# A change to a kernel

A Trainium2 kernel in raw Bass. Each change is traced through the code before it is run; then its result is given, and at the end why.

## The inputs

From the reference program:

~~~python
kernel_name = 'mk_pixart_seq_d2_seqx_r4_8d52cf'
~~~

The reference program's inputs, by name, type and shape:

~~~text
x: float32 [2, 1024, 256]
ctx_1024: float32 [2, 154, 256]
cond_1024: float32 [2, 256]
L0_xcond_Wq: float32 [256, 256]
L0_xcond_bq: float32 [256]
L0_xcond_Wkv: float32 [256, 512]
L0_xcond_bkv: float32 [512]
L0_xcond_Wp: float32 [256, 256]
L0_xcond_bp: float32 [256]
L0_xcond_Wss_q: float32 [256, 512]
L0_xcond_bss_q: float32 [512]
L0_xcond_Wss_kv: float32 [256, 512]
L0_xcond_bss_kv: float32 [512]
L1_xcond_ln_gamma: float32 [256]
L1_xcond_ln_beta: float32 [256]
L1_xcond_Wq: float32 [256, 256]
L1_xcond_Wk: float32 [256, 256]
L1_xcond_Wv: float32 [256, 256]
L1_xcond_router_W: float32 [768, 3]
L1_xcond_router_b: float32 [3]
L1_xcond_e_w1: float32 [3, 768, 512]
L1_xcond_e_b1: float32 [3, 512]
L1_xcond_e_w2: float32 [3, 512, 256]
L1_xcond_e_b2: float32 [3, 256]
L1_xcond_gate_w1: float32 [768, 256]
L1_xcond_gate_b1: float32 [256]
L1_xcond_gate_w2: float32 [256, 256]
L1_xcond_gate_b2: float32 [256]
L1_xcond_out_w: float32 [256, 256]
L1_xcond_out_b: float32 [256]
~~~

## The kernel

This version passes the check below. Parts that the changes do not touch are left out, as marked.

~~~python
from contextlib import ExitStack
import numpy as np
import concourse.bass as bass
from concourse import mybir
F32 = mybir.dt.float32
F32R = mybir.dt.float32r
I32 = mybir.dt.int32
ALU = mybir.AluOpType
ACT = mybir.ActivationFunctionType
AXX = mybir.AxisListType.X
P = 128
B, LQ, D = 2, 1024, 256
LK = 154
NH, DH = 16, 16
KC = D // P
CT = 512
NC = B * LQ // CT
CPB = NC // B
TJ = CT // P
GH = 4
NG = NH // GH
NU = NG + 1
GR = NC * NG
KP = 160
KT = LK - P
E, RH = 3, 512
# ... lines 27 to 29 left out
W1N = M1 * P
SC1 = LK + E
EPS = 1e-5
TAIL3 = 96
# ... lines 34 to 50 left out
def build(nc, dram, out):
    ctx = ExitStack()
    with ctx:
        def sem(name):
            return ctx.enter_context(nc.semaphore(name))
        def sb(name, shape, dt=F32, where=ctx):
            return where.enter_context(nc.sbuf_tensor(name, list(shape), dt))
        pair = ctx.enter_context(nc.psum_tensor("pair", [P, 2, 512], F32))
        bank = [ctx.enter_context(nc.psum_tensor(f"bank{i}", [P, 512], F32)) for i in range(6)]
        B_S, B_P, B_ST, B_U, B_TOK = [pair[:, i, :] for i in range(2)], bank[0:2], bank[2:4], bank[4], bank[5]
# ... lines 61 to 67 stand in the diff
        negI = sb("negI", (P, P), F32R)
        w1h = sb("w1h", (P, KC, W1N), F32R)
        w1l = sb("w1l", (P, KC, W1N), F32R)
        pre0 = ExitStack()
# ... lines 72 to 77 left out
        b2 = sb("b2", (P, E, D))
# ... lines 79 to 93 left out
        pk = sb("pk", (P, KC, B, KP), F32, ops)
        outb = sb("outb_sb", (P, D), F32, ops)
        ops.close()
        w1_ = ExitStack()
# ... lines 98 to 112 stand in the diff
        wql = sb("wql", (P, KC, NG, P), F32R, l0)
        ssc = sb("ssc", (P, 8, B), F32, l0)
        vmain = sb("vmain", (P, B, NH, 32), F32, l0)
        vtail = sb("vtail", (P, B, NG, P), F32, l0)
        lnt = sb("lnt", (P, 2, D), F32, l0)
        xh = sb("xh", (P, KC, CT), F32R, l0)
        xl = sb("xl", (P, KC, CT), F32R, l0)
        xf = sb("xf", (P, KC, CT), F32, l0)
        nm = sb("nm", (P, 2, TJ, P), F32R, l0)
# ... lines 122 to 129 left out
        kg = sb("kg", (P, NG, B, LK), F32R, pre)
        pre.close()
        qh = sb("qh", (P, 2, CT), F32R, l0)
        ql = sb("ql", (P, 2, CT), F32R, l0)
        z = sb("z", (P, 2, D), F32, l0)
        zt = sb("zt", (P, 2, KC, P), F32, l0)
        pt = sb("pt", (P, GH + 1, CT), F32, l0)
        u = sb("u", (P, NU, CT), F32, l0)
        csilu = sb("csilu", (P, KC, B), F32, l0)
# ... lines 139 to 158 stand in the diff
        nmx = sb("nmx", (P, 2), F32, l1)
        sme = sb("sme", (P, 2), F32, l1)
        rec = sb("rec", (P, 2), F32, l1)
        lg = sb("lg", (P, TJ, E), F32, l1)
        lw = sb("lw", (P, TJ, E), F32, l1)
# ... lines 164 to 170 stand in the diff
        ld_x = [sem(f"ld_x{c}") for c in range(NC)]
        NW1 = W1N // 256
        PE_PIECES = [("w1a", i) for i in range(4)] + [("ew2T", i) for i in range(3)]
        ld_a, ld_b = [sem(f"ld_piece{i}") for i in range(7)], [sem(f"ld_w1n{i}") for i in range(NW1)]
        stored = sem("stored")
        silu_d, ss_mm, ss_r = sem("silu_done"), sem("ss_mm"), sem("ss_ready")
        zeroed, neg_r, wq_r = sem("zeroed"), sem("neg_ready"), sem("wq_split")
        cl_r, cl_t, xkv_r, x4_r, ones_r = sem("ctx_ln"), sem("ctx_t"), sem("xkv_ready"), sem("xkv4_ready"), sem("ones_ready")
        k_mm, kh_r, kg_r, v_mm, v_r, ka_r, kb_r = sem("k_mm"), sem("kh_ready"), sem("kg_ready"), sem("v_mm"), sem("v_ready"), sem("ka_ready"), sem("kb_ready")
        prep_mm, prep_r, w1_r = sem("prep_mm"), sem("prep_ready"), sem("w1_split")
        ln_r, ln_t, xf_r, xh_r, xl_r = sem("ln_ready"), sem("ln_taken"), sem("xf_ready"), sem("xh_ready"), sem("xl_ready")
        pj_d, qh_r, ql_r = sem("proj_done"), sem("qh_ready"), sem("ql_ready")
        s1_d, mx_d, nm_d = sem("rowscores_done"), sem("max_done"), sem("shift_added")
        st_d, ex_d, av_d, u_r = sem("keyscores_done"), sem("exp_done"), sem("av_done"), sem("u_ready")
        uz_d, z_r, zt_d, zt_r = sem("uz_done"), sem("z_ready"), sem("zt_done"), sem("zt_ready")
        wp_d, xb_r, x1_r = sem("wp_done"), sem("xb_ready"), sem("x1_ready")
# ... lines 187 to 193 stand in the diff
        OPS = [("pk", 0), ("pk", 1), ("kq", 0), ("kq", 1), ("v", 0), ("v", 1), ("mr", 0), ("mr", 1), ("b2", 0), ("b2", 1), ("cr",)]
        PREP = OPS + [("anchor", i) for i in range(4)] + [("w2", i, hf) for i in range(3) for hf in range(2)]
        PI = {t: n for n, t in enumerate(PREP)}
        def tile_steps(n):
            return ("uz", n), ("zt", n), ("wp", n)
        def l0_steps():
            yield ("proj", 0)
            for q in range(TJ):
                yield ("rows", 0, q)
            yield ("proj", 1)
            yield ("shift", 0)
            prep = 0
            for g in range(GR):
# ... lines 207 to 220 stand in the diff
                        prep += 1
                yield ("keys", g, 0)
                if n < GR:
                    yield ("rows", n, 0)
                yield ("keys", g, 1)
                yield from fill[0]
                yield ("keys", g, 2)
                if n < GR:
                    yield ("rows", n, 1)
# ... lines 230 to 236 left out
                if n < GR:
                    yield ("rows", n, 3)
                yield from fill[4]
                if m < GR:
                    yield ("proj", m)
                if n < GR:
                    yield ("shift", n)
                yield ("av", g)
# ... lines 245 to 250 stand in the diff
            n = TJ * c
            yield (("ln_stats", c),)
            yield (("ln", c, 0),)
# ... lines 254 to 260 stand in the diff
                if j > 0:
                    group += (("wtr", n + j - 1),)
                if j < TJ:
                    group += (("weights", n + j),)
                if j + 1 < TJ:
                    group += (("score", n + j + 1),)
# ... lines 267 to 279 stand in the diff
                take = front1(c + 1) if c + 1 < NC else iter(())
                experts = iter([("expert", c, e, j) for e in (0, 1) for j in range(TJ)])
                for i, m in enumerate(HORD):
                    yield ("hidden", c, m)
                    if 2 <= i < 6:
                        yield ("gate", TJ * c + i - 2)
                    if i < 4:
                        if c:
                            yield ("expert", c - 1, 2, i)
                    elif i >= 6:
                        yield next(experts)
                    yield from next(take, ())
            for j in range(TJ):
                yield ("expert", NC - 1, 2, j)
# ... lines 294 to 298 left out
        def walk(steps, parts):
            for s in steps:
                if s[0] in parts:
                    parts[s[0]](*s[1:])
        block = ctx.enter_context(nc.Block())
        @block.sync
        def _(sp):
            def load(dst, name):
                sp.dma_start(dst, dram[name]).then_inc(ld[name], 16)
            load(wss[:], "wss")
            load(small[:], "small")
            load(wk[:], "wk")
            load(wv[:], "wv")
            load(bv[:], "bv")
            load(wp[:], "wp")
            for c in range(1, NC):
                sp.dma_start(x[:, TJ * c:TJ * c + TJ, :], dram["x"][:, TJ * c:TJ * c + TJ, :]).then_inc(ld_x[c], 16)
            for n, (name, i) in enumerate(PE_PIECES):
                if n:
                    pname, pi = PE_PIECES[n - 1]
                    sp.wait_ge(prep_mm, 1 + PI[("anchor", pi) if pname == "w1a" else ("w2", pi, 1)])
                w = min(512, SHAPES[name][2] - 512 * i)
                sp.dma_start(stage[0][:, :, 0:w], dram[name][:, :, 512 * i:512 * i + w]).then_inc(ld_a[n], 16)
            sp.wait_ge(prep_r, len(OPS))
            load(w1e[:], "w1e")
            sp.wait_ge(x1_r, TJ * NC)
            load(gw2[:], "gw2")
            load(gb2[:], "gb2")
            for c in range(NC):
                sp.wait_ge(o_r, TJ * c + TJ)
                sp.dma_start(out[:, TJ * c:TJ * c + TJ, :], x[:, TJ * c:TJ * c + TJ, :]).then_inc(stored, 16)
            sp.wait_ge(stored, 16 * NC)
        @block.gpsimd
        def _(pool):
            count = [0]
            def link(ins):
                count[0] += 1
# ... lines 336 to 348 stand in the diff
                r = slice(32 * j, 32 * j + 32)
                for dst, o, w in ((P * j, 0, P), (P * GH + 32 * j, P, KT)):
                    g_.tensor_scalar(kb[r, :, :, dst:dst + w].rearrange("p b g n -> p g b n"), kh[r, :, :, o:o + w],
                                     small[r, SM["m0"][0]:SM["m0"][1]], small[r, SM["m16"][0]:SM["m16"][1]],
                                     ALU.mult, ALU.add).then_inc(kb_r, 1)
                    pool.wait_ge(kb_r, 2 * j + (1 if w == P else 2))
            for j in range(GH):
# ... lines 356 to 358 left out
            g_.tensor_copy(kq[:, :, :, LK:SC1], sm("rwn", 0, KC * E).rearrange("p (k e) -> p k e", k=KC)
                           .unsqueeze(2).broadcast_to([P, KC, B, E])).then_inc(ones_r, 1)
            pool.wait_ge(ones_r, 1)
            def xb(c, half):
                if (c, half) == (0, 0):
                    pool.wait_ge(ld["bp"], 16)
                for j in (2 * half, 2 * half + 1):
                    n = TJ * c + j
                    pool.wait_ge(ln_r, n + 1)
                    g_.tensor_tensor(x[:, n, :], x[:, n, :], bp[:], ALU.add).then_inc(xb_r, 1)
            def piece(i):
                o = slice(256 * i, 256 * i + 256)
                pool.wait_ge(ld_b[i], 16)
                g_.tensor_copy(w1h[:, :, o], stage[1][:]).then_inc(w1_r, 1)
                pool.wait_ge(w1_r, 2 * i + 1)
                g_.tensor_tensor(w1l[:, :, o], stage[1][:], w1h[:, :, o], ALU.subtract).then_inc(w1_r, 1)
# ... lines 375 to 377 left out
            def av(g):
                if g < NW1:
                    piece(g)
            pool.dma_start(stage[1][:], dram["w1n"][:, :, 0:256]).then_inc(ld_b[0], 16)
# ... lines 382 to 403 stand in the diff
                n = TJ * c + j
                pool.wait_ge(y_r, TJ * (E * c + e) + j + 1)
                pool.wait_ge(th_r, n + 1)
# ... lines 407 to 414 stand in the diff
                act.dma_start(dst, dram[name]).then_inc(ld[name], 16)
            load(ctxt[:], "ctx")
            act.dma_start(x[:, 0:TJ, :], dram["x"][:, 0:TJ, :]).then_inc(ld_x[0], 16)
            load(ident[:], "ident")
            load(wq[:], "wq")
            load(bp[:], "bp")
            load(ctxT[:], "ctxT")
            load(pw[:, 0], "pwqT")
# ... lines 423 to 436 left out
            def xt(c, half):
                b = c // CPB
                act.wait_ge(ln_t, 2 * c + half + 1)
                if c:
                    act.wait_ge(xl_r, 2 * (c - 1) + half + 1)
                o = 2 * P * half
                for k in range(KC):
                    A(xf[:, k, o:o + 2 * P], B_TOK[:, 2 * P * k:2 * P * k + 2 * P], ACT.Identity, bias=ssc[:, 2 + k, b:b + 1],
                      scale=ssc[:, k, b:b + 1]).then_inc(xf_r, 1)
            xt(0, 0)
            xt(0, 1)
            for gi in range(NG):
                act.wait_ge(k_mm, gi + 1)
                A(kh[:, gi], K_BANK[gi][:, 0:B * KP].rearrange("p (b n) -> p b n", b=B), ACT.Identity,
                  bias=sm("bk", gi)).then_inc(kh_r, 1)
            act.wait_ge(ld["wq"], 16)
            A(wqh[:], wq[:], ACT.Copy).then_inc(wq_r, 1)
            def proj(g):
                act.wait_ge(pj_d, g + 1)
                if g >= 2:
                    act.wait_ge(st_d, (GH + 1) * (g - 1))
                A(qh[:, g % 2, :], B_P[g % 2][:, :], ACT.Identity, bias=sm("bq", g % NG)).then_inc(qh_r, 1)
            def keys(g, k):
                n = (GH + 1) * g + k
                act.wait_ge(st_d, n + 1)
                if k == 0 and g:
                    act.wait_ge(av_d, g)
# ... lines 464 to 466 left out
            def av(g):
                c = g // NG
                act.wait_ge(av_d, g + 1)
                if g >= NU:
                    act.wait_ge(uz_d, TJ * ((g - NU) // NG + 1))
                A(u[:, g % NU, :], B_U[:, :], ACT.Copy).then_inc(u_r, 1)
            def ztr(n):
                act.wait_ge(zt_d, n + 1)
# ... lines 475 to 486 stand in the diff
                    A(mt[32:64, 1, o], src[32:64, 0:w], ACT.Copy).then_inc(m_h, 1)
                    A(mt[0:32, 1, o], src[32:64, 0:w], ACT.Copy).then_inc(m_h, 1)
                else:
                    A(mh[:, b, o], src[:, 0:w], ACT.Copy).then_inc(m_h, 1)
            def nxf_(c):
# ... lines 492 to 494 left out
                for k in range(KC):
                    if c:
                        act.wait_ge(nl_r, KC * (c - 1) + k + 1)
                    A(nxf[:, k, :], feat(c)[k], ACT.Identity, bias=sm("beta", k), scale=sm("gamma", k)).then_inc(nf_r, 1)
            def score(n):
                act.wait_ge(nm1_r, n + 1)
                if n >= 2:
                    act.wait_ge(lg_r, n - 1)
                A(pe_[:, n % 2, :], B_SC[:, 0:LK], ACT.Exp, bias=nmx[:, n % 2:n % 2 + 1],
# ... lines 504 to 509 stand in the diff
                A(wt[:, c % 2, :], feat(c)[1][0:TAIL3, :], ACT.Copy).then_inc(wh_r, 1)
                act.wait_ge(le_r, 2 * c + 1)
                A(le[:], lg[:], ACT.Exp).then_inc(le_r, 1)
            def hidden(c, m):
                n = M1 * c + HORD.index(m)
                act.wait_ge(h_mm, n + 1)
                q = E * c + m // 4
# ... lines 517 to 519 left out
                elif q >= 2:
                    act.wait_ge(y_mm, TJ * (q - 1))
                A(hid_buf(c, m), B_H[n % 2][:, :], ACT.Silu, bias=ab1[:, m, c // CPB:c // CPB + 1]).then_inc(h_r, 1)
            def gate(n):
                act.wait_ge(gz_r, n + 1)
# ... lines 525 to 531 stand in the diff
            V = nc.vector
            count = [0]
            def link(ins):
                count[0] += 1
                ins.then_inc(dch, 1)
                dve.wait_ge(dch, count[0])
            def stats(tiles):
                for t, src in tiles:
# ... lines 540 to 558 left out
            def norm(c, half):
                for j in (2 * half, 2 * half + 1):
                    n = TJ * c + j
                    if n >= 2:
                        dve.wait_ge(ln_t, 2 * c + half)
                    normalised(lnt[:, j % 2, :], j, x[:, n, :]).then_inc(ln_r, 1)
            def xsplit(c, half):
                o = slice(2 * P * half, 2 * P * half + 2 * P)
                dve.wait_ge(xf_r, KC * (2 * c + half + 1))
                if c:
                    dve.wait_ge(pj_d, NG * c)
                V.tensor_copy(xh[:, :, o], xf[:, :, o]).then_inc(xh_r, 1)
                dve.wait_ge(xh_r, 2 * c + half + 1)
                V.tensor_tensor(xl[:, :, o], xf[:, :, o], xh[:, :, o], ALU.subtract).then_inc(xl_r, 1)
# ... lines 573 to 583 left out
            for i in range(0, 8, 2):
                ins = V.scalar_tensor_tensor(ssc[:, i:i + 2, :], B_U[:, B * i:B * (i + 2)].rearrange("p (m b) -> p m b", b=B),
# ... lines 586 to 591 left out
            V.tensor_scalar(negI[:], ident[:], -1.0, None, ALU.mult).then_inc(neg_r, 1)
# ... lines 593 to 597 left out
            for gi in range(NG):
                dve.wait_ge(kh_r, gi + 1)
                link(V.tensor_scalar(kg[:, gi], kh[:, gi, :, 0:LK], sm("m1"), None, ALU.mult))
                V.scalar_tensor_tensor(kg[:, gi], K_BANK[gi][:, 0:B * KP].rearrange("p (b n) -> p b n", b=B)[:, :, 0:LK],
                                       sm("bk", gi), kg[:, gi], ALU.add, ALU.subtract).then_inc(kg_r, 1)
            dve.wait_ge(kg_r, NG)
            xsplit(0, 1)
            dve.wait_ge(wq_r, 1)
            V.tensor_tensor(wql[:], wq[:], wqh[:], ALU.subtract).then_inc(wq_r, 1)
            dve.wait_ge(zeroed, 1)
            for j in range(GH):
                r = slice(32 * j, 32 * j + 32)
                for dst, o, w in ((LK * j, 0, LK), (LK * GH + 32 * j, P, KT)):
# ... lines 611 to 617 stand in the diff
                dve.wait_ge(v_mm, n + 1)
                if not tail:
                    V.tensor_tensor(vmain[:, b, :, 0:DH], src[:, 0:D].rearrange("p (h d) -> p h d", h=NH),
                                    bv[:].rearrange("p (h d) -> p h d", h=NH), ALU.add).then_inc(v_r, 1)
                else:
                    link(V.tensor_tensor(vtf[:], src[:, 0:D], bv[:], ALU.add))
                    for j in range(GH):
                        r = slice(32 * j, 32 * j + 32)
                        ins = V.tensor_scalar(vtail[r, b, :, 32 * j:32 * j + DH],
                                              vtf[r, :].rearrange("p (g j d) -> p g j d", g=NG, j=GH)[:, :, j, :],
                                              small[r, SM["m26"][0]:SM["m26"][1]], None, ALU.mult)
                    ins.then_inc(v_r, 1)
                    dve.wait_ge(v_r, n + 1)
            def chunk_stats(c, half):
                if half == 0:
                    dve.wait_ge(ld_x[c], 16)
# ... lines 634 to 644 stand in the diff
                if g >= 2:
                    dve.wait_ge(nm_d, g - 1)
                V.tensor_reduce(nm[:, g % 2, q, :].rearrange("p (h w) -> p h w", w=32)[:, :, DH:DH + 1],
                                pair[:, :, 0:2 * LK].rearrange("p s (a n) -> p s a n", a=2), AXX, ALU.max).then_inc(mx_d, 1)
            def shift(g):
                dve.wait_ge(nm_d, g + 1)
                dve.wait_ge(qh_r, g + 1)
                if g >= 2:
                    dve.wait_ge(st_d, (GH + 1) * (g - 1))
                V.scalar_tensor_tensor(ql[:, g % 2, :], B_P[g % 2][:, :], sm("bq", g % NG), qh[:, g % 2, :],
                                       ALU.add, ALU.subtract).then_inc(ql_r, 1)
            def uz(n):
# ... lines 657 to 661 left out
                V.tensor_tensor(z[:, n % 2, :].rearrange("p (h d) -> p h d", h=NH), heads[:, :, 0:DH],
                                rz[:].unsqueeze(2).broadcast_to([P, NH, DH]), ALU.mult).then_inc(z_r, 1)
            def wproj(n):
                dve.wait_ge(wp_d, n + 1)
                dve.wait_ge(xb_r, n + 1)
                V.tensor_tensor(x[:, n, :], B_TOK[:, 0:D], x[:, n, :], ALU.add).then_inc(x1_r, 1)
            def prep(n):
                t = PREP[n]
                dve.wait_ge(prep_mm, n + 1)
                src = B_TOK
                if t[0] == "anchor":
                    m0 = 4 * t[1]
                    w = min(4, M1 - m0)
                    ins = V.tensor_tensor(ab1[:, m0:m0 + w, :], src[:, 0:B * w].rearrange("p (m b) -> p m b", m=w),
# ... lines 676 to 688 left out
                elif t[0] == "mr":
                    ins = V.tensor_copy(mr[:, t[1]], src[:, 0:E * LK].rearrange("p (e n) -> p e n", e=E))
                elif t[0] == "b2":
                    w = 2 - t[1]
                    dve.wait_ge(ld["outb"], 16)
                    ins = V.tensor_tensor(b2[:, 2 * t[1]:2 * t[1] + w, :], src[:, 0:w * D].rearrange("p (e n) -> p e n", e=w),
                                          outb[:].unsqueeze(1).broadcast_to([P, w, D]), ALU.add)
                else:
# ... lines 697 to 709 stand in the diff
                    V.tensor_tensor(mt[32:64, 0, o], src[0:32, 0:w], mt[0:32, 0, o], ALU.subtract)
                    ins = V.tensor_tensor(mt[32:64, 1, o], src[32:64, 0:w], mt[32:64, 1, o], ALU.subtract)
                else:
                    ins = V.tensor_tensor(ml[:, b, o], src[:, 0:w], mh[:, b, o], ALU.subtract)
                ins.then_inc(m_l, 1)
            def ln_stats(c):
                dve.wait_ge(x1_r, TJ * (c + 1))
                stats([(j, x[:, TJ * c + j, :]) for j in range(TJ)])
# ... lines 718 to 724 stand in the diff
                    if n >= 2:
                        dve.wait_ge(l_t, n - 1)
                    normalised(lnt1[:, n % 2, :], j, x[:, n, :]).then_inc(l_r, 1)
            def nxsplit(c):
                for k in range(KC):
# ... lines 730 to 738 stand in the diff
                if j == 0 and n:
                    dve.wait_ge(le_r, 2 * (n // TJ))
                link(V.tensor_copy(lg[:, j, :], B_SC[:, LK:SC1]))
                V.tensor_reduce(nmx[:, n % 2:n % 2 + 1], B_SC[:, 0:LK], AXX, ALU.max, negate=True).then_inc(nm1_r, 1)
            def weights(n):
                j, b, i = n % TJ, n // TJ // CPB, n % 2
                dve.wait_ge(e1_d, n + 1)
                link(V.reciprocal(rec[:, i:i + 1], sme[:, i:i + 1]))
# ... lines 747 to 749 left out
                V.tensor_scalar(pn3[:, i, :, 0:KT], pe_[:, i, P:LK].unsqueeze(1).broadcast_to([P, 3, KT]),
                                rec[:, i:i + 1], None, ALU.mult).then_inc(pn_r, 1)
# ... lines 752 to 756 left out
                ins.then_inc(lg_r, 1)
            def router(c):
                b = c // CPB
                dve.wait_ge(wh_r, 2 * c + 1)
                V.tensor_tensor(wl[:, c % 2, :], feat(c)[0][:, :], wh[:, c % 2, :], ALU.subtract).then_inc(w_r, 1)
                dve.wait_ge(wh_r, 2 * c + 2)
                V.tensor_tensor(wt[64:96, c % 2, :], feat(c)[1][64:96, :], wt[64:96, c % 2, :], ALU.subtract).then_inc(w_r, 1)
                dve.wait_ge(lg_r, TJ * (c + 1))
                link(V.tensor_tensor(lg[:], lg[:], lw[:], ALU.add))
                link(V.tensor_tensor(lg[:], lg[:], cr[:, b, :].unsqueeze(1).broadcast_to([P, TJ, E]), ALU.add))
                link(V.tensor_reduce(lx[:], lg[:], AXX, ALU.max))
                V.tensor_tensor(lg[:], lg[:], lx[:].unsqueeze(2).broadcast_to([P, TJ, E]), ALU.subtract).then_inc(le_r, 1)
# ... lines 769 to 776 stand in the diff
                if n == 0:
                    dve.wait_ge(ld["gb2"], 16)
                dve.wait_ge(g_mm, n + 1)
                if n >= 2:
                    dve.wait_ge(th_r, n - 1)
# ... lines 782 to 799 stand in the diff
            mm = nc.tensor.matmul
            def same(column):
                return column.broadcast_to([P, P])
            def passes(dst, terms, first=True, last=True, free=False):
                for i, (a, b_) in enumerate(terms):
                    ins = mm(dst, a, b_, start=first and i == 0, stop=last and i == len(terms) - 1,
# ... lines 806 to 820 left out
            def take_tok(freed, value):
                if tok[0] is not None:
                    pe.wait_ge(tok[0], tok[1])
                tok[0], tok[1] = freed, value
            def xt(c, half):
                take_tok(xf_r, KC * (2 * c + half + 1))
                for j in (2 * half, 2 * half + 1):
                    pe.wait_ge(ln_r, TJ * c + j + 1)
                    for k in range(KC):
                        ins = nc.tensor.transpose(B_TOK[:, 2 * P * k + P * (j % 2):2 * P * k + P * (j % 2) + P],
                                                  lnt[:, j % 2, P * k:P * k + P], ident[:])
                ins.then_inc(ln_t, 1)
# ... lines 833 to 844 left out
            for n in range(2 * B):
                b, tail = n % B, n // B
# ... lines 847 to 850 left out
            def proj(g):
                c, gi = divmod(g, NG)
# ... lines 853 to 863 left out
                passes(B_P[g % 2][:, :], terms, last=False, free=True).then_inc(pj_d, 1)
            def rows(g, q):
                c, gi = divmod(g, NG)
# ... lines 867 to 877 left out
            def shift(g):
# ... lines 879 to 883 left out
                ins.then_inc(nm_d, 1)
            def keys(g, k):
                c, gi = divmod(g, NG)
# ... lines 887 to 890 left out
                if n == 0:
                    pe.wait_ge(kb_r, 2 * GH)
# ... lines 893 to 900 left out
            def av(g):
                c, gi = divmod(g, NG)
# ... lines 903 to 908 left out
                for j in range(GH):
                    pe.wait_ge(ex_d, (GH + 1) * g + j + 1)
                    mm(B_U[32 * j:32 * j + 32, :], vmain[:, b, GH * gi + j, :], pt[:, j, :], start=True, stop=False,
                       skip_group_check=True)
                pe.wait_ge(ex_d, (GH + 1) * (g + 1))
                mm(B_U[:, :], vtail[:, b, gi, :], pt[:, GH, :], start=False, stop=True,
                   skip_group_check=True).then_inc(av_d, 1)
            def uz(n):
                c, j = divmod(n, TJ)
                pe.wait_ge(u_r, NG * (c + 1))
# ... lines 919 to 922 left out
            def ztr(n):
# ... lines 924 to 927 left out
            def wproj(n):
                if n == 0:
                    pe.wait_ge(ld["wp"], 16)
                take_tok(x1_r, n + 1)
                passes(B_TOK[:, 0:D], [(zt[:, n % 2, k, :], wp[:, k, :]) for k in range(KC)]).then_inc(wp_d, 1)
            def prep(n):
                t = PREP[n]
                if n:
                    pe.wait_ge(prep_r, n)
# ... lines 937 to 961 left out
                elif t[0] == "mr":
                    for e in range(E):
                        ins = passes(bk_[:, LK * e:LK * e + LK], [(same(sm("rwe", E * k + e)), vf[:, k, t[1], 0:LK]) for k in range(KC)])
                elif t[0] == "b2":
                    pe.wait_ge(ld["outw"], 16)
                    for e in range(2 * t[1], min(2 * t[1] + 2, E)):
                        o = D * (e - 2 * t[1])
                        ins = passes(bk_[:, o:o + D], [(same(sm("eb2", E * k + e)), outw[:, k, :]) for k in range(KC)])
                else:
# ... lines 971 to 990 stand in the diff
                         w1e[:, k, 512 * i:512 * i + w]) for k in range(KC)]).then_inc(m_mm, 1)
            def nxt(c, half):
                if c and half == 0:
                    pe.wait_ge(w_r, 2 * c)
                    pe.wait_ge(x1_r, TJ * NC)
                elif half == 0:
                    pe.wait_ge(mx_d, TJ * GR)
                for j in (2 * half, 2 * half + 1):
# ... lines 999 to 1003 left out
            def score(n):
                c, j = divmod(n, TJ)
                pe.wait_ge(nf_r, KC * (c + 1))
                if n == 0:
                    pe.wait_ge(prep_r, PI[("cr",)] + 1)
                    pe.wait_ge(ql_r, GR)
                if n:
                    pe.wait_ge(e1_d, n)
                passes(B_SC[:, 0:SC1], [(nxf[:, k, P * j:P * j + P], kq[:, k, c // CPB, :]) for k in range(KC)]).then_inc(sc_d, 1)
            def wtr(n):
# ... lines 1014 to 1018 left out
            def hidden(c, m):
                n = M1 * c + HORD.index(m)
                b = c // CPB
                if n == 0:
                    pe.wait_ge(w1_r, 2 * NW1)
                if m == HB:
                    pe.wait_ge(nl_r, KC * (c + 1))
                    pe.wait_ge(w_r, 2 * (c + 1))
                    pe.wait_ge(m_l, len(MP))
# ... lines 1028 to 1034 stand in the diff
                terms += [(mh[:, b, o], wh[:, c % 2, :]), (mh[:, b, o], wl[:, c % 2, :]), (ml[:, b, o], wh[:, c % 2, :]),
                          (mt[:, b, o], wt[:, c % 2, :])]
                passes(B_H[n % 2][:, :], terms).then_inc(h_mm, 1)
            def gate(n):
# ... lines 1039 to 1044 left out
                passes(B_G[:, 0:D], [(hg[:, k, P * j:P * j + P], gw2[:, k, :]) for k in range(KC)]).then_inc(g_mm, 1)
            def expert(c, e, j):
                q = E * c + e
                n = TJ * q + j
                pe.wait_ge(h_r, M1 * c + GB + 4 * (e + 1))
# ... lines 1050 to 1056 stand in the diff
    chunks = lambda w: w.reshape(w.shape[0] // P, P, -1).transpose(1, 0, 2)
    rep = lambda row, n=P: np.broadcast_to(row, (n,) + row.shape)
    x, ctx_, cond = f("x"), f("ctx_1024"), f("cond_1024")
    zeros = lambda *s: np.zeros(s, x.dtype)
    twice = lambda w: np.repeat(w.reshape(-1, NG, GH, 1, DH), 2, axis=3).reshape(w.shape[0], NG * P)
# ... lines 1062 to 1106 left out
~~~

## The check

Each version is built for the chip and then run in the instruction-level simulator with its race detector on. The run must end, and the outputs must be finite and agree with the reference within bounds. A version can fail by a data race, a semaphore race, a deadlock, NaN or inf, wrong values, a read of memory that it has not written, or a refusal by the build. The simulator fills memory that was never written with NaN and refuses most reads of bytes that still belong to an earlier tile.

## Change 1, to the kernel above

~~~diff
--- before.py
+++ after.py
@@ -61,7 +61,7 @@
         B_Y, B_G, B_SC, B_H, B_F = B_S, bank[0], bank[1], bank[2:4], bank[4:6]
         K_BANK = [B_ST[0], B_ST[1], B_P[0], B_P[1]]
         V_BANK = [B_U, B_TOK, B_S[0], B_S[1]]
-        M_BANK = [B_H[0], B_H[1], B_U, B_G]
+        M_BANK = [B_TOK] * 4 + [B_H[0], B_H[1], B_U, B_G] * 2
         x = sb("x_sb", (P, NC * TJ, D))
         small = sb("small_sb", (P, SMW))
         ident = sb("ident_sb", (P, P))
@@ -98,15 +98,15 @@
         w1e = sb("w1e_sb", (P, KC, W1N), F32, w1_)
         w1_.close()
         late = ExitStack()
-        bs = sb("bs", (P, TJ, D), F32, late)
         acc = sb("acc", (P, TJ, D), F32, late)
         gz = sb("gz", (P, 2, D), F32, late)
         th = sb("th", (P, TJ, D), F32, late)
         late.close()
         sb("place", (P, KC, W1N))
         l0 = ExitStack()
-        ka = sb("ka", (P, B, NG, GH * LK + P), F32R, l0)
-        kb = sb("kb", (P, B, NG, GH * P + P), F32R, l0)
+        KAW, KBW = GH * LK + P, GH * P + P
+        keys_ = sb("keys", (P, B, NG, KAW + KBW), F32R, l0)
+        ka, kb = keys_[:, :, :, 0:KAW], keys_[:, :, :, KAW:KAW + KBW]
         bp = sb("bp_sb", (P, D), F32, l0)
         wp = sb("wp_sb", (P, KC, D), F32, l0)
         wqh = sb("wqh", (P, KC, NG, P), F32R, l0)
@@ -139,20 +139,18 @@
         outw = sb("outw_sb", (P, KC, D), F32, l0)
         l0.close()
         l1 = ExitStack()
-        mh = sb("mh", (P, B, W1N), F32R, l1)
-        ml = sb("ml", (P, B, W1N), F32R, l1)
-        mt = sb("mt", (TAIL3, B, W1N), F32R, l1)
+        m_ = sb("m_ev", (P, B, 3, W1N), F32R, l1)
+        mh, ml, mt = m_[:, :, 0, :], m_[:, :, 1, :], m_[0:TAIL3, :, 2, :]
         gw2 = sb("gw2_sb", (P, KC, D), F32, l1)
         gb2 = sb("gb2_sb", (P, D), F32, l1)
         hg = sb("hg", (P, GB, CT), F32, l1)
+        lnt1 = sb("lnt1", (P, 2, D), F32, l1)
         wh = sb("wh", (P, 2, CT), F32R, l1)
         wl = sb("wl", (P, 2, CT), F32R, l1)
         wt = sb("wt", (TAIL3, 2, CT), F32R, l1)
+        pe_ = sb("pe_", (P, 2, LK), F32, l1)
         nxf = sb("nxf", (P, KC, CT), F32, l1)
-        nxh = sb("nxh", (P, 2, KC, CT), F32R, l1)
-        nxl = sb("nxl", (P, 2, KC, CT), F32R, l1)
-        lnt1 = sb("lnt1", (P, 2, D), F32, l1)
-        pe_ = sb("pe_", (P, 2, LK), F32, l1)
+        nx0 = sb("nx0", (P, 2, KC, CT), F32R, l1)
         pn = sb("pn", (P, 2, P), F32, l1)
         pn3 = sb("pn3", (P, 2, 3, 32), F32, l1)
         ttr = sb("ttr", (P, LK), F32, l1)
@@ -164,7 +162,8 @@
         lx = sb("lx", (P, TJ), F32, l1)
         le = sb("le", (P, TJ, E), F32, l1)
         pr = sb("pr", (P, 2, TJ, E), F32, l1)
-        pb = sb("pb", (P, D), F32, l1)
+        nx1 = sb("nx1", (P, 2, KC, CT), F32R, l1)
+        nx = (nx0, nx1)
         hid = sb("hid", (P, 2, 4, CT), F32, l1)
         l1.close()
         ld = {n: sem(f"ld_{n}") for n in SHAPES if n not in ("x", "w1n", "w1a", "ew2T")}
@@ -187,7 +186,7 @@
         m_mm, m_h, m_l = sem("m_mm"), sem("m_hi"), sem("m_lo")
         l_r, l_t, nf_r, nh_r, nl_r = sem("l_ready"), sem("l_taken"), sem("nxf_ready"), sem("nxh_ready"), sem("nxl_ready")
         sc_d, nm1_r, e1_d, pn_r, w_t = sem("sc_done"), sem("nmx_ready"), sem("e1_done"), sem("pn_ready"), sem("w_taken")
-        wh_r, w_r, lg_r, le_r, pr_r, bs_r = sem("wh_ready"), sem("w_ready"), sem("lg_ready"), sem("le_ready"), sem("pr_ready"), sem("bs_ready")
+        wh_r, w_r, lg_r, le_r, pr_r = sem("wh_ready"), sem("w_ready"), sem("lg_ready"), sem("le_ready"), sem("pr_ready")
         h_mm, h_r, g_mm, gz_r, th_r = sem("h_mm"), sem("h_ready"), sem("g_mm"), sem("gz_ready"), sem("th_ready")
         y_mm, y_r, o_r = sem("y_mm"), sem("y_used"), sem("out_ready")
         dch, pch = sem("vector_chain"), sem("pool_chain")
@@ -207,14 +206,29 @@
                 c, gi = divmod(g, NG)
                 n, m = g + 1, g + 2
                 fill = [()] * 6
+                first = list(front1(0))
                 if c > 0 and gi < 2:
                     fill = [(s,) for t in (0, 1) for s in tile_steps(TJ * (c - 1) + 2 * gi + t)]
                 if c + 1 < NC:
                     if gi < 2:
                         fill[3] += (("stats", c + 1, gi),)
+                    if gi == 1:
+                        fill[5] += (("norm", c + 1, 0),)
                     elif gi == 2:
-                        fill[0] += (("xt", c + 1, 0),)
-                        fill[2] += (("xt", c + 1, 1),)
+                        fill[0] += (("xt", c + 1, 0), ("norm", c + 1, 1))
+                        fill[1] += (("xt", c + 1, 1), ("split", c + 1, 0))
+                        fill[2] += (("split", c + 1, 1),)
+                if c >= CPB and gi >= 2:
+                    fill[3] += (("m", 2 * (c - CPB) + gi - 2),)
+                if g == GR - 2:
+                    fill[0] += tuple(first[0])
+                    fill[3] += tuple(first[1])
+                    fill[5] += tuple(first[2])
+                elif g == GR - 1:
+                    fill[0] += tuple(first[3])
+                    fill[1] += tuple(first[4])
+                    fill[3] += tuple(first[5])
+                    fill[5] += tuple(first[6])
                 for i in ((1, 3, 5) if c == 0 else (3, 5) if gi >= 2 else ()):
                     if prep < len(PREP):
                         fill[i] += (("prep", prep),)
@@ -245,6 +259,7 @@
                 yield from fill[5]
             assert prep == len(PREP)
         MP = [(b, i) for b in range(B) for i in range(4)] + [(None, i) for i in range(4)]
+        NM0 = 4
         def m_hi(n):
             return n + 1 if n < 4 * B else 4 * B + 3 * (n + 1 - 4 * B)
         def front1(c):
@@ -254,7 +269,8 @@
             yield (("nxt", c, 0), ("ln", c, 1))
             yield (("nxt", c, 1),)
             yield (("nxf", c),)
-            yield ()
+            if c:
+                yield ()
             yield (("score", n),)
             for j in range(TJ + 1):
                 group = ()
@@ -267,13 +283,12 @@
                 yield group
             yield (("router", c),)
         def between_steps():
-            first = front1(0)
+            first = iter(list(front1(0))[7:])
             tail = [s for j in range(TJ) for s in tile_steps(TJ * (NC - 1) + j)]
-            yield from next(first)
-            yield from next(first)
-            for n in range(len(MP)):
+            for n in range(len(tail)):
                 yield tail[n]
-                yield ("m", n)
+                if n < len(MP) - NM0:
+                    yield ("m", NM0 + n)
                 yield from next(first, ())
         def l1_steps():
             for c in range(NC):
@@ -336,13 +351,12 @@
                 ins.then_inc(pch, 1)
                 pool.wait_ge(pch, count[0])
             g_ = nc.gpsimd
-            g_.memset(ka[:].bitcast(F32), 0.0).then_inc(zeroed, 1)
-            g_.memset(kb[:].bitcast(F32), 0.0).then_inc(zeroed, 1)
+            g_.memset(keys_[:].bitcast(F32), 0.0).then_inc(zeroed, 1)
             g_.memset(nm[:].bitcast(F32), 0.0).then_inc(zeroed, 1)
             link(g_.memset(vmain[:], 0.0))
             g_.memset(vmain[:, :, :, DH:DH + 1], 1.0).then_inc(zeroed, 1)
             g_.memset(vtail[:], 0.0).then_inc(zeroed, 1)
-            pool.wait_ge(zeroed, 5)
+            pool.wait_ge(zeroed, 4)
             pool.wait_ge(ld["small"], 16)
             pool.wait_ge(kh_r, NG)
             for j in range(GH):
@@ -382,22 +396,6 @@
             xb(0, 0)
             xb(0, 1)
             walk(l0_steps(), {"xt": xb, "av": av})
-            def router(c):
-                pool.wait_ge(pr_r, c + 1)
-                if c == 0:
-                    pool.wait_ge(prep_r, len(PREP))
-                    pool.wait_ge(m_mm, len(MP))
-                if c:
-                    pool.wait_ge(y_r, 4 * E * (c - 1) + TJ)
-                for j in range(TJ):
-                    link(g_.tensor_scalar(bs[:, j, :], b2[:, 0, :], pr[:, c % 2, j, 0:1], None, ALU.mult))
-                    for e in (1, 2):
-                        link(g_.tensor_scalar(pb[:], b2[:, e, :], pr[:, c % 2, j, e:e + 1], None, ALU.mult))
-                        ins = g_.tensor_tensor(bs[:, j, :], bs[:, j, :], pb[:], ALU.add)
-                        if e == 1:
-                            link(ins)
-                    ins.then_inc(bs_r, 1)
-                    pool.wait_ge(bs_r, TJ * c + j + 1)
             def expert(c, e, j):
                 if e < E - 1:
                     return
@@ -407,8 +405,7 @@
                 link(g_.tensor_scalar(th[:, j, :], th[:, j, :], 1.0, None, ALU.add))
                 link(g_.tensor_tensor(acc[:, j, :], th[:, j, :], acc[:, j, :], ALU.mult))
                 g_.tensor_tensor(x[:, n, :], x[:, n, :], acc[:, j, :], ALU.add).then_inc(o_r, 1)
-            router(0)
-            walk(l1_steps(), {"router": router, "expert": expert})
+            walk(l1_steps(), {"expert": expert})
         @block.scalar
         def _(act):
             def load(dst, name):
@@ -475,12 +472,11 @@
                 if n >= 2:
                     act.wait_ge(wp_d, n - 1)
                 A(zt[:, n % 2, :, :], B_TOK[:, 0:D].rearrange("p (k n) -> p k n", k=KC), ACT.Copy).then_inc(zt_r, 1)
-            walk(l0_steps(), {"xt": xt, "proj": proj, "keys": keys, "av": av, "zt": ztr})
             def mpiece(n):
                 b, i = MP[n]
                 w = min(512, W1N - 512 * i)
                 act.wait_ge(m_mm, n + 1)
-                src = M_BANK[n % 4]
+                src = M_BANK[n]
                 o = slice(512 * i, 512 * i + w)
                 if b is None:
                     A(mt[0:32, 0, o], src[0:32, 0:w], ACT.Copy).then_inc(m_h, 1)
@@ -504,6 +500,8 @@
                   accum_out=sme[:, n % 2:n % 2 + 1]).then_inc(e1_d, 1)
             def router(c):
                 act.wait_ge(w_t, TJ * (c + 1))
+                if c == 0:
+                    act.wait_ge(av_d, GR)
                 if c >= 2:
                     act.wait_ge(h_mm, M1 * (c - 1))
                 A(wh[:, c % 2, :], feat(c)[0][:, :], ACT.Copy).then_inc(wh_r, 1)
@@ -525,7 +523,9 @@
                 if n >= TJ:
                     act.wait_ge(o_r, n - TJ + 1)
                 A(th[:, n % TJ, :], gz[:, n % 2, :], ACT.Tanh, scale=0.5).then_inc(th_r, 1)
-            walk(between_steps(), {"zt": ztr, "m": mpiece, "nxf": nxf_, "score": score, "router": router})
+            first = {"m": mpiece, "nxf": nxf_, "score": score, "router": router}
+            walk(l0_steps(), {"xt": xt, "proj": proj, "keys": keys, "av": av, "zt": ztr, **first})
+            walk(between_steps(), {"zt": ztr, **first})
             walk(l1_steps(), {"nxf": nxf_, "score": score, "router": router, "hidden": hidden, "gate": gate})
         @block.vector
         def _(dve):
@@ -611,7 +611,7 @@
                     ins = V.tensor_copy(ka[r, :, :, dst:dst + w].rearrange("p b g n -> p g b n"), kg[r, :, :, o:o + w])
             ins.then_inc(ka_r, 1)
             dve.wait_ge(ld["bv"], 16)
-            dve.wait_ge(zeroed, 5)
+            dve.wait_ge(zeroed, 4)
             for n in range(2 * B):
                 b, tail = n % B, n // B
                 src = V_BANK[n]
@@ -634,11 +634,6 @@
                 stats([(j, x[:, TJ * c + j, :]) for j in (2 * half, 2 * half + 1)])
                 if half:
                     rsqrt()
-            def xt(c, half):
-                if half == 0:
-                    norm(c, 0)
-                    norm(c, 1)
-                xsplit(c, half)
             def rows(g, q):
                 n = TJ * g + q
                 dve.wait_ge(s1_d, n + 1)
@@ -697,13 +692,12 @@
                     ins = V.tensor_tensor(cr[:], src[:, 0:B * E].rearrange("p (b e) -> p b e", b=B),
                                           sm("rb", 0, E).unsqueeze(1).broadcast_to([P, B, E]), ALU.add)
                 ins.then_inc(prep_r, 1)
-            walk(l0_steps(), {"stats": chunk_stats, "xt": xt, "rows": rows, "shift": shift, "uz": uz, "wp": wproj, "prep": prep})
             def mpiece(n):
                 b, i = MP[n]
                 w = min(512, W1N - 512 * i)
                 o = slice(512 * i, 512 * i + w)
                 dve.wait_ge(m_h, m_hi(n))
-                src = M_BANK[n % 4]
+                src = M_BANK[n]
                 if b is None:
                     V.tensor_copy(mt[64:96, 0, o], src[0:32, 0:w])
                     V.tensor_copy(mt[64:96, 1, o], src[32:64, 0:w])
@@ -718,7 +712,8 @@
                 rsqrt()
             def ln(c, half):
                 if c == 0 and half == 0:
-                    dve.wait_ge(av_d, GR)
+                    dve.wait_ge(pj_d, GR)
+                    dve.wait_ge(nm_d, GR)
                     link(V.memset(pn3[:], 0.0))
                 for j in (2 * half, 2 * half + 1):
                     n = TJ * c + j
@@ -730,9 +725,9 @@
                     dve.wait_ge(nf_r, KC * c + k + 1)
                     if c >= 2:
                         dve.wait_ge(h_mm, M1 * (c - 1))
-                    V.tensor_copy(nxh[:, c % 2, k, :], nxf[:, k, :]).then_inc(nh_r, 1)
+                    V.tensor_copy(nx[c % 2][:, 0, k, :], nxf[:, k, :]).then_inc(nh_r, 1)
                     dve.wait_ge(nh_r, KC * c + k + 1)
-                    V.tensor_tensor(nxl[:, c % 2, k, :], nxf[:, k, :], nxh[:, c % 2, k, :], ALU.subtract).then_inc(nl_r, 1)
+                    V.tensor_tensor(nx[c % 2][:, 1, k, :], nxf[:, k, :], nx[c % 2][:, 0, k, :], ALU.subtract).then_inc(nl_r, 1)
             def score(n):
                 j = n % TJ
                 dve.wait_ge(sc_d, n + 1)
@@ -769,8 +764,6 @@
                 dve.wait_ge(le_r, 2 * c + 2)
                 link(V.tensor_reduce(lx[:], le[:], AXX, ALU.add))
                 link(V.reciprocal(lx[:], lx[:]))
-                if c >= 2:
-                    dve.wait_ge(bs_r, TJ * (c - 1))
                 V.scalar_tensor_tensor(pr[:, c % 2], le[:], 0.5, lx[:].unsqueeze(2).broadcast_to([P, TJ, E]),
                                        ALU.mult, ALU.mult).then_inc(pr_r, 1)
             def gate(n):
@@ -782,18 +775,21 @@
                 V.tensor_tensor(gz[:, n % 2, :], B_G[:, 0:D], gb2[:], ALU.add).then_inc(gz_r, 1)
             def expert(c, e, j):
                 n = TJ * (E * c + e) + j
-                dve.wait_ge(y_mm, n + 1)
+                a, p_ = acc[:, j, :], pr[:, c % 2, j, e:e + 1]
                 if e == 0:
-                    dve.wait_ge(bs_r, TJ * c + j + 1)
                     if c:
                         dve.wait_ge(o_r, TJ * (c - 1) + j + 1)
+                    link(V.tensor_scalar(a, b2[:, e, :], p_, None, ALU.mult))
                 else:
-                    dve.wait_ge(y_r, n - TJ + 1)
-                V.scalar_tensor_tensor(acc[:, j, :], B_Y[n % 2][:, 0:D], pr[:, c % 2, j, e:e + 1],
-                                       bs[:, j, :] if e == 0 else acc[:, j, :], ALU.mult, ALU.add).then_inc(y_r, 1)
+                    link(V.scalar_tensor_tensor(a, b2[:, e, :], p_, a, ALU.mult, ALU.add))
+                dve.wait_ge(y_mm, n + 1)
+                V.scalar_tensor_tensor(a, B_Y[n % 2][:, 0:D], p_, a, ALU.mult, ALU.add).then_inc(y_r, 1)
             front_parts = {"ln_stats": ln_stats, "ln": ln, "nxf": nxsplit, "score": score, "weights": weights,
                            "router": router}
-            walk(between_steps(), {"uz": uz, "wp": wproj, "m": mpiece, **front_parts})
+            out_parts = {"uz": uz, "wp": wproj, "m": mpiece}
+            walk(l0_steps(), {"stats": chunk_stats, "norm": norm, "split": xsplit, "rows": rows, "shift": shift, "prep": prep,
+                              **out_parts, **front_parts})
+            walk(between_steps(), {**out_parts, **front_parts})
             walk(l1_steps(), {"gate": gate, "expert": expert, **front_parts})
         @block.tensor
         def _(pe):
@@ -971,20 +967,21 @@
                     for b in range(B):
                         ins = passes(bk_[:, E * b:E * b + E], [(same(sm("cond", B * k + b)), sm("rwa", E * k, E)) for k in range(KC)])
                 ins.then_inc(prep_mm, 1)
-            walk(l0_steps(), {"xt": xt, "proj": proj, "rows": rows, "shift": shift, "keys": keys, "av": av,
-                              "uz": uz, "zt": ztr, "wp": wproj, "prep": prep})
             def mpiece(n):
                 b, i = MP[n]
                 w = min(512, W1N - 512 * i)
                 if n == 0:
                     pe.wait_ge(ld["w1e"], 16)
-                    pe.wait_ge(prep_r, len(PREP))
+                    pe.wait_ge(prep_r, len(OPS))
+                if n < NM0:
+                    take_tok(m_l, n + 1)
+                if n == NM0:
                     pe.wait_ge(ex_d, (GH + 1) * GR)
                     pe.wait_ge(u_r, GR)
                     pe.wait_ge(ql_r, GR)
-                if n >= 4:
+                if n >= NM0 + 4:
                     pe.wait_ge(m_l, n - 3)
-                src = M_BANK[n % 4]
+                src = M_BANK[n]
                 rows_ = P if b is not None else 32 * B
                 passes(src[0:rows_, 0:w],
                        [((vt[:, k].rearrange("p b n -> p (b n)") if b is None else vf[:, k, b, 0:P]),
@@ -1028,7 +1025,7 @@
                 if n >= 2:
                     pe.wait_ge(h_r, n - 1)
                 o = slice(P * m, P * m + P)
-                h, l = nxh[:, c % 2], nxl[:, c % 2]
+                h, l = nx[c % 2][:, 0], nx[c % 2][:, 1]
                 terms = []
                 for k in range(KC):
                     terms += [(w1h[:, k, o], h[:, k, :]), (w1h[:, k, o], l[:, k, :]), (w1l[:, k, o], h[:, k, :])]
@@ -1050,7 +1047,11 @@
                 if n >= 2:
                     pe.wait_ge(y_r, n - 1)
                 passes(B_Y[n % 2][:, 0:D], [(hid[:, q % 2, r, P * j:P * j + P], w2[:, 4 * e + r, :]) for r in range(4)]).then_inc(y_mm, 1)
-            walk(between_steps(), {"uz": uz, "zt": ztr, "wp": wproj, "m": mpiece, "nxt": nxt, "score": score, "wtr": wtr})
+            rows_parts = {"uz": uz, "zt": ztr, "wp": wproj, "m": mpiece}
+            front_parts = {"nxt": nxt, "score": score, "wtr": wtr}
+            walk(l0_steps(), {"xt": xt, "proj": proj, "rows": rows, "shift": shift, "keys": keys, "av": av, "prep": prep,
+                              **rows_parts, **front_parts})
+            walk(between_steps(), {**rows_parts, **front_parts})
             walk(l1_steps(), {"nxt": nxt, "score": score, "wtr": wtr, "hidden": hidden, "gate": gate, "expert": expert})
 def laid_out(v):
     f = lambda name: np.ascontiguousarray(v[name])
~~~

### Trace

**1. The hunks in order.**
- M_BANK gets 12 entries; pieces 0–3 use B_TOK.
- `bs` leaves `late`. `ka`/`kb` become slices of `keys_`.
- `mh/ml/mt` become slices of `m_`. `lnt1`, `pe_` move forward; `nxh/nxl` become `nx0/nx1`; `pb` goes. `bs_r` goes.
- l0_steps gains `norm`, `split`, `m` pieces 0–3 and `first[0..6]`. front1 drops its empty step for c=0. between_steps starts at `first[7:]` and piece 4.
- Pool: one memset instead of two (`zeroed` ends at 4), `router` removed.
- ACT: `router(0)` waits `av_d`; walks merged.
- DVE: `xt` split up; `ln(0,0)` waits `pj_d` and `nm_d` instead of `av_d`; `nx` renamed; `expert` applies b2 itself.
- PE: mpiece waits changed; walks merged.

**2. Sizes.** NC=4, NG=4, GR=16, TJ=4, KC=2. `PE_PIECES` has four w1a pieces of up to 512 columns, and hidden indices run over M1. The printed anchors and "m // 4" bound M1 between 13 and 16, and `W1N // 256` pieces need it even. With 12 expert blocks plus a gate of KC=2 blocks it is taken as 14, so W1N=1792.

**3. `keys_` against `m_`.** `keys_` is 2·4·(744+640)·4 = 44288 bytes, the old ka+kb sum. Its b=0 half is [0,22144). `m_` is 2·3·1792·4 = 43008 bytes; pieces 0–3 are (0,0)…(0,3) and write mh/ml of b=0, bytes [0,14336). Are keys of batch 0 still read then? Piece 0 comes at c=2, gi=2, and batch 0 serves c=0,1. PE issues the piece's matmul after those reads, matmuls complete in program order (the Trainium skill's TensorE page), and ACT writes only after `act.wait_ge(m_mm, n + 1)`. Closed. Piece 4 first waits `ex_d` 80, `u_r` 16, `ql_r` 16. Closed.

**4. B_TOK for pieces 0–3.** `take_tok(m_l, n + 1)` waits for the previous owner and makes the next one wait for `m_l`. ACT reads, then DVE reads after `m_h`, then `m_l` rises. No collision. The `prep_r >= len(OPS)` wait is met: preps 0–11 are in chunk 0, and w1e is loaded after that same count.

**5. `zeroed`.** The increments are keys, nm, vmain, vtail: four. Printed waits ask for 1 and 4. Any wait in left-out lines cannot be judged.

**6. Norm and split.** For c+1=1: stats at g=0 and g=1 fill[3], norm half 0 at g=1 fill[5], xt half 0 then norm half 1 at g=2 fill[0]. norm half 1 waits `ln_t >= 2c+1`, met by xt half 0 ahead of it on PE. split waits `xf_r` and `pj_d` 4; proj(3) is issued at g=1. Order holds.

**7. Pool router removed: who orders `pr` and `b2`?** Nothing waits on `pr_r` now. DVE writes pr in router and reads it in expert. For c=0, router comes at the fifth between step; afterwards DVE still runs uz and wp, and wp waits `wp_d`, which follows a z written after pr. DVE is strict FIFO by the TensorE page. Later chunks have linked experts and gates between. b2 was written by DVE and followed by `prep_mm` waits that depend on `prep_r`. acc: the next expert's `link` waits on a later DVE instruction before the same j returns; for e=0, c>0 the `o_r` wait stays. acc over w1e: all pieces have passed DVE's `m_h` by then. Closed.

**8. The moved front: where do `first[0..6]` fall?** front1(0) is: [0] ln_stats, [1] ln(0,0), [2] nxt 0 and ln(0,1), [3] nxt 1, [4] nxf, [5] score 0, [6] weights 0 and score 1. At g = GR−2 = 14, `fill[3] += tuple(first[1])`, so DVE meets ln(0,0) in fill[3] of g=14. It first does

`dve.wait_ge(pj_d, GR)` and `dve.wait_ge(nm_d, GR)`.

pj_d reaches 16 with proj(15), issued at g=13 since m=g+2. Met.

**9. When does `nm_d` reach 16?** PE's shift ends `ins.then_inc(nm_d, 1)`, one per call; DVE's own `dve.wait_ge(nm_d, g + 1)` in shift agrees. The calls are shift(0) before the loop and shift(g+1) in turn g. So the sixteenth is shift(15), in turn g=14, at `if n < GR: yield ("shift", n)`. On entering fill[3] of g=14, at most shift(14), from turn 13, has run: nm_d = 15.

**10. Is fill[3] before shift in that turn?** The printed order is keys 0, rows(15,0), keys 1, fill[0], keys 2, rows(15,1), seven left-out lines, `if n < GR: yield ("rows", n, 3)`, fill[4], proj, shift, av, fill[5]. The printed tail holds fill[4] and fill[5] only, so fill[3] lies in the gap, ahead of rows(15,3). DVE walks the same generator with both `rows` and `ln`, so its stream has ln(0,0) before rows(15,3).

**11. Can PE complete shift(15) without DVE's rows(15,3)?** DVE's rows writes `nm[:, g % 2, q, :]` with `.then_inc(mx_d, 1)`; shift adds nm into the projection bank (the semaphore is named "shift_added"). The PE body of shift is left out, but it consumes nm for q=3, and only DVE's rows(15,3) produces that slice. A correct PE shift has to wait for it: mx_d = 64. DVE cannot issue it while held at nm_d >= 16. Even before that, DVE's `if g >= 2: dve.wait_ge(nm_d, g - 1)` frees nm for reuse only on shift's completion, which confirms shift is the reader.

**12. The cycle.** DVE at ln(0,0) waits for nm_d = 16 from PE shift(15); shift(15) waits for mx_d = 64 from DVE rows(15,3), queued behind ln(0,0). Pool and ACT add no nm_d increments. The former wait `av_d >= GR` stood in between_steps, after all of l0, so it had no such problem. The new wait would be satisfiable from fill[5] of g=14 on.

**13. Remaining places.** ACT router(0)'s `av_d >= GR` is met from between_steps, after av(15). nxt(0,0) on PE waits `mx_d, TJ * GR` = 64 and falls in fill[5] of g=14, after rows(15,3); harmless by itself. lnt1 lands at about byte 50176, over wqh/wql, which the pj_d wait covers. The positions of later l1 buffers depend on left-out l0 lines and cannot be summed.

**14. Weighing.** The step 12 cycle does not depend on timing and is met before any l1 overlap could matter. Its only unprinted links are fill[3]'s exact line, bounded by the printed tail, and PE shift's wait on the nm it reads. The forecast is a deadlock in turn g=14.

Verdict before the run: it deadlocks (chance of passing: 5 in 100).

### Result

The version deadlocked.

~~~text
DeadlockException: Deadlock detected!
simulate(): machine quiescent with 8 timeline(s) still parked — deadlock:
  Core 0: PE waits for SP, SP waits for PE.
  Core 0: PE is stuck at I-3557 (EventSemaphore, just before kernel.py:801): ld_w1e (Sem114) is 0 and must be >= 16. SP I-75 (DMACopy, kernel.py:322) would add 16, but comes 2 instructions after I-71, where SP is stuck.
  Core 0: SP is stuck at I-71 (DMACopy, kernel.py:336): prep_mm (Sem156) is 16 and must be >= 17. PE I-3567 (Matmult, kernel.py:801) would add 1, but comes 8 instructions after I-3557, where PE is stuck; 4 more instructions would add to it.
  Core 0: DVE is stuck at I-1586 (TensorTensor, kernel.py:707): m_hi (Sem182) is 0 and must be >= 1. ACT I-579 (Activation, kernel.py:486) would add 1, but ACT is stuck at it; 19 more instructions would add to it.
  Core 0: PL is stuck at I-200 (EventSemaphore, just before kernel.py:405): y_used (Sem205) is 0 and must be >= 9. DVE I-1968 (TensorScalarPtr, kernel.py:786) would add 1, but comes 238 instructions after I-1586, where DVE is stuck; 47 more instructions would add to it.
  Core 0: ACT is stuck at I-579 (Activation, kernel.py:486): m_mm (Sem181) is 0 and must be >= 1. PE I-3559 (Matmult, kernel.py:801) would add 1, but comes 2 instructions after I-3557, where PE is stuck; 11 more instructions would add to it.
~~~

## Trying a fix

PE is stuck at `ld_w1e` >= 16 in piece 0, in turn g=10. SP loads `w1e` only after its whole `PE_PIECES` loop. SP is stuck at `prep_mm` >= 17, which guards piece ("ew2T", 1). Preps 0 to 11 run in chunk 0, 12 to 15 in turns 6 and 7, and prep 16 follows `("m", 0)` in fill[3] of turn 10. Neither side can go on; ACT, DVE and Pool only follow. The change moved piece 0 ahead of preps 16 to 20 and left the load behind. The load must precede the 17 wait; after the 15 wait its own `prep_r` guard still holds. Step 12 names a second cycle, hidden here: `first[1]` needs `nm_d` 16 before shift(15). It has to move to fill[5], with its waits kept whole.

~~~diff
--- before.py
+++ after.py
@@ -223,6 +223,5 @@
                 if g == GR - 2:
                     fill[0] += tuple(first[0])
-                    fill[3] += tuple(first[1])
-                    fill[5] += tuple(first[2])
+                    fill[5] += tuple(first[1]) + tuple(first[2])
                 elif g == GR - 1:
                     fill[0] += tuple(first[3])
@@ -335,6 +334,7 @@
                 w = min(512, SHAPES[name][2] - 512 * i)
                 sp.dma_start(stage[0][:, :, 0:w], dram[name][:, :, 512 * i:512 * i + w]).then_inc(ld_a[n], 16)
-            sp.wait_ge(prep_r, len(OPS))
-            load(w1e[:], "w1e")
+                if n == 4:
+                    sp.wait_ge(prep_r, len(OPS))
+                    load(w1e[:], "w1e")
             sp.wait_ge(x1_r, TJ * NC)
             load(gw2[:], "gw2")
~~~

SP passes its 15 wait in turn 7, so `w1e` is on its way before turn 10. In fill[5] of turn 14, proj(15) and shift(15) already stand ahead of ln(0,0), and nxt(0,0) still follows it. The main risk is that `w1e` now lands earlier, over bytes whose left-out users the former 19 wait may have covered. Later overlaps between l0 and l1 buffers have also not been exercised yet. Both seem less likely than a pass. Chance of passing: 77 in 100.

The patched version passed the check.

The run confirms that the early load opens the cycle; the patched version was not run on a chip. It cures the fault, with every wait kept in value. That the earlier `w1e` load overwrites nothing still in use rests on this pass, since some users of those bytes are in left-out lines. It gives up ln(0,0)'s place in fill[3] of turn 14. That hunk was not run alone, so the second cycle stays argued, resting on left-out lines. "It has to move to fill[5]" is too strong: fill[0] of turn 15 also follows shift(15).

## Why change 1 failed

The deciding rule comes from the code and the message: an engine's queue stops at an unmet wait, and nothing behind that wait is issued. Before change 1 the pieces began in between_steps, after every prep, so SP had always reached the load.

The same rule decides the second fault, if fill[3] stands where step 10 puts it: a wait for the last shift must not stand ahead of the row maxima which that shift needs.

A chip would hang too, since the Trainium skill's page on debugging hangs names unsatisfiable semaphore waits as a cause.

The trace in hindsight. The outcome was right, but by another cause than the one that stopped the run. Step 4 passed over that one: "w1e is loaded after that same count" is not enough, because the load also stood behind the piece loop, whose last wait is for `prep_mm` 19. Step 14's "deadlock in turn g=14" is false: the machine stopped at g=10. Its "before any l1 overlap could matter" is false too, since pieces 0 to 3 are placed from turn 10 on and write `m_` over the bytes of `keys_`.

Steps 8 to 12 describe a second cycle, which the printed order supports. It rests on the left-out line of fill[3] and PE's left-out shift body, and no run reached it. The patched version lacks it.

Step 2's M1 of 14 was inferred. Step 13's last sentence is too wide: the l1 positions do not depend on l0 lines, and with that M1 the printed lines place `wh` to `nx0` over `wql` to `xf`. Only what lies past `nm` in l0 rests on left-out lines. The patched version's pass reports no race from the overlaps that step 13 did not sum, for that version's order.

To carry over. When work moves earlier in one engine's stream, follow each semaphore it waits on to the issuing queue, and check every wait ahead of that issue against work now behind the moved step.
